# Stationary operand and PSUM output range of the pairwise dot-product matmuls

A Trainium2 kernel in raw Bass, reviewed for correctness before it was run.

## The reference

~~~python
import numpy as np
import jax
import jax.numpy as jnp
def _softmax(x, axis=-1):
    return jax.nn.softmax(x, axis=axis)
def _gelu(x):
    return jax.nn.gelu(x, approximate=True)
def _silu(x):
    return jax.nn.silu(x)
def _sigmoid(x):
    return jax.nn.sigmoid(x)
def _layernorm(x, axis=-1, eps=1e-05):
    m = jnp.mean(x, axis=axis, keepdims=True)
    v = jnp.var(x, axis=axis, keepdims=True)
    return (x - m) / jnp.sqrt(v + eps)
def _scatter_add(tgt, idx, src, axis=0):
    return tgt.at[idx].add(src)
def _segment_sum(src, seg, n):
    return jax.ops.segment_sum(src, seg, n)
kernel_name = 'mk_dlrm_tower_d1_rec_r8_2e50d0'
def setup_inputs(seed: int=0):
    np.random.seed(seed)
    _w = jnp.asarray
    def _rec_inputs():
        import jax
        import jax.numpy as jnp
        _tk = jax.random.key(seed)
        dense_ctx = jax.random.normal(jax.random.fold_in(_tk, 190), (2048, 16), jnp.float32)
        ids = jnp.stack([jax.random.randint(jax.random.fold_in(_tk, 200 + f), (2048,), 0, v, jnp.int32) for f, v in enumerate([1250, 12500, 1000, 1000, 1250, 1250, 1000, 1000, 1000, 125000, 12500, 12500, 1000, 12500, 1250, 12500, 1000, 1250, 1250, 1000, 12500, 1250, 1000, 12500, 1000, 12500, 1000])], axis=1)
        tbl_0 = 0.05 * jax.random.normal(jax.random.fold_in(_tk, 500 + 0), (1250, 128), jnp.float32)
        tbl_1 = 0.05 * jax.random.normal(jax.random.fold_in(_tk, 500 + 1), (12500, 128), jnp.float32)
        tbl_2 = 0.05 * jax.random.normal(jax.random.fold_in(_tk, 500 + 2), (1000, 128), jnp.float32)
        tbl_3 = 0.05 * jax.random.normal(jax.random.fold_in(_tk, 500 + 3), (1000, 128), jnp.float32)
        tbl_4 = 0.05 * jax.random.normal(jax.random.fold_in(_tk, 500 + 4), (1250, 128), jnp.float32)
        tbl_5 = 0.05 * jax.random.normal(jax.random.fold_in(_tk, 500 + 5), (1250, 128), jnp.float32)
        tbl_6 = 0.05 * jax.random.normal(jax.random.fold_in(_tk, 500 + 6), (1000, 128), jnp.float32)
        tbl_7 = 0.05 * jax.random.normal(jax.random.fold_in(_tk, 500 + 7), (1000, 128), jnp.float32)
        tbl_8 = 0.05 * jax.random.normal(jax.random.fold_in(_tk, 500 + 8), (1000, 128), jnp.float32)
        tbl_9 = 0.05 * jax.random.normal(jax.random.fold_in(_tk, 500 + 9), (125000, 128), jnp.float32)
        tbl_10 = 0.05 * jax.random.normal(jax.random.fold_in(_tk, 500 + 10), (12500, 128), jnp.float32)
        tbl_11 = 0.05 * jax.random.normal(jax.random.fold_in(_tk, 500 + 11), (12500, 128), jnp.float32)
        tbl_12 = 0.05 * jax.random.normal(jax.random.fold_in(_tk, 500 + 12), (1000, 128), jnp.float32)
        tbl_13 = 0.05 * jax.random.normal(jax.random.fold_in(_tk, 500 + 13), (12500, 128), jnp.float32)
        tbl_14 = 0.05 * jax.random.normal(jax.random.fold_in(_tk, 500 + 14), (1250, 128), jnp.float32)
        tbl_15 = 0.05 * jax.random.normal(jax.random.fold_in(_tk, 500 + 15), (12500, 128), jnp.float32)
        tbl_16 = 0.05 * jax.random.normal(jax.random.fold_in(_tk, 500 + 16), (1000, 128), jnp.float32)
        tbl_17 = 0.05 * jax.random.normal(jax.random.fold_in(_tk, 500 + 17), (1250, 128), jnp.float32)
        tbl_18 = 0.05 * jax.random.normal(jax.random.fold_in(_tk, 500 + 18), (1250, 128), jnp.float32)
        tbl_19 = 0.05 * jax.random.normal(jax.random.fold_in(_tk, 500 + 19), (1000, 128), jnp.float32)
        tbl_20 = 0.05 * jax.random.normal(jax.random.fold_in(_tk, 500 + 20), (12500, 128), jnp.float32)
        tbl_21 = 0.05 * jax.random.normal(jax.random.fold_in(_tk, 500 + 21), (1250, 128), jnp.float32)
        tbl_22 = 0.05 * jax.random.normal(jax.random.fold_in(_tk, 500 + 22), (1000, 128), jnp.float32)
        tbl_23 = 0.05 * jax.random.normal(jax.random.fold_in(_tk, 500 + 23), (12500, 128), jnp.float32)
        tbl_24 = 0.05 * jax.random.normal(jax.random.fold_in(_tk, 500 + 24), (1000, 128), jnp.float32)
        tbl_25 = 0.05 * jax.random.normal(jax.random.fold_in(_tk, 500 + 25), (12500, 128), jnp.float32)
        tbl_26 = 0.05 * jax.random.normal(jax.random.fold_in(_tk, 500 + 26), (1000, 128), jnp.float32)
        _rk = jax.random.fold_in(_tk, 7)
        W_top1 = 0.0521996 * jax.random.normal(jax.random.fold_in(_tk, 801), (367, 512), jnp.float32)
        W_top2 = 0.0441942 * jax.random.normal(jax.random.fold_in(_tk, 802), (512, 256), jnp.float32)
        W_top3 = 0.0625 * jax.random.normal(jax.random.fold_in(_tk, 803), (256, 1), jnp.float32)
        b_top1 = jnp.zeros((512,), jnp.float32)
        b_top2 = jnp.zeros((256,), jnp.float32)
        return (dense_ctx, ids, tbl_0, tbl_1, tbl_2, tbl_3, tbl_4, tbl_5, tbl_6, tbl_7, tbl_8, tbl_9, tbl_10, tbl_11, tbl_12, tbl_13, tbl_14, tbl_15, tbl_16, tbl_17, tbl_18, tbl_19, tbl_20, tbl_21, tbl_22, tbl_23, tbl_24, tbl_25, tbl_26, W_top1, b_top1, W_top2, b_top2, W_top3)
    dense_ctx, ids, tbl_0, tbl_1, tbl_2, tbl_3, tbl_4, tbl_5, tbl_6, tbl_7, tbl_8, tbl_9, tbl_10, tbl_11, tbl_12, tbl_13, tbl_14, tbl_15, tbl_16, tbl_17, tbl_18, tbl_19, tbl_20, tbl_21, tbl_22, tbl_23, tbl_24, tbl_25, tbl_26, W_top1, b_top1, W_top2, b_top2, W_top3 = _rec_inputs()
    def _L0_rec_setup():
        import jax, jax.numpy as jnp
        import numpy as np
        def _tri_indices(num_feas):
            return np.array([i * num_feas + j for j in range(1, num_feas) for i in range(j)], dtype=np.int32)
        key = jax.random.key(seed)
        batch, num_feas, embed_dim = (2048, 27, 128)
        inputs = jax.random.normal(key, (batch, num_feas, embed_dim), dtype=jnp.float32)
        return {'inputs': inputs, 'num_feas': num_feas}
    _L0_rec_all = _L0_rec_setup()
    _L0_rec_in = {k: v for k, v in _L0_rec_all.items() if k in ()}
    del _L0_rec_all
    return {'dense_ctx': dense_ctx, 'ids': ids, 'tbl_0': tbl_0, 'tbl_1': tbl_1, 'tbl_2': tbl_2, 'tbl_3': tbl_3, 'tbl_4': tbl_4, 'tbl_5': tbl_5, 'tbl_6': tbl_6, 'tbl_7': tbl_7, 'tbl_8': tbl_8, 'tbl_9': tbl_9, 'tbl_10': tbl_10, 'tbl_11': tbl_11, 'tbl_12': tbl_12, 'tbl_13': tbl_13, 'tbl_14': tbl_14, 'tbl_15': tbl_15, 'tbl_16': tbl_16, 'tbl_17': tbl_17, 'tbl_18': tbl_18, 'tbl_19': tbl_19, 'tbl_20': tbl_20, 'tbl_21': tbl_21, 'tbl_22': tbl_22, 'tbl_23': tbl_23, 'tbl_24': tbl_24, 'tbl_25': tbl_25, 'tbl_26': tbl_26, 'W_top1': W_top1, 'b_top1': b_top1, 'W_top2': W_top2, 'b_top2': b_top2, 'W_top3': W_top3}
def reference(dense_ctx, ids, tbl_0, tbl_1, tbl_2, tbl_3, tbl_4, tbl_5, tbl_6, tbl_7, tbl_8, tbl_9, tbl_10, tbl_11, tbl_12, tbl_13, tbl_14, tbl_15, tbl_16, tbl_17, tbl_18, tbl_19, tbl_20, tbl_21, tbl_22, tbl_23, tbl_24, tbl_25, tbl_26, W_top1, b_top1, W_top2, b_top2, W_top3):
    import jax
    import jax.numpy as jnp
    def _L0_rec_ref(inputs, num_feas):
        import jax, jax.numpy as jnp
        import numpy as np
        def _tri_indices(num_feas):
            return np.array([i * num_feas + j for j in range(1, num_feas) for i in range(j)], dtype=np.int32)
        dot = jnp.einsum('bnd,bmd->bnm', inputs, inputs)
        idx = jnp.asarray(_tri_indices(num_feas))
        flat = dot.reshape(inputs.shape[0], num_feas * num_feas)
        return flat[:, idx]
    e = jnp.stack([tbl_0[ids[:, 0]], tbl_1[ids[:, 1]], tbl_2[ids[:, 2]], tbl_3[ids[:, 3]], tbl_4[ids[:, 4]], tbl_5[ids[:, 5]], tbl_6[ids[:, 6]], tbl_7[ids[:, 7]], tbl_8[ids[:, 8]], tbl_9[ids[:, 9]], tbl_10[ids[:, 10]], tbl_11[ids[:, 11]], tbl_12[ids[:, 12]], tbl_13[ids[:, 13]], tbl_14[ids[:, 14]], tbl_15[ids[:, 15]], tbl_16[ids[:, 16]], tbl_17[ids[:, 17]], tbl_18[ids[:, 18]], tbl_19[ids[:, 19]], tbl_20[ids[:, 20]], tbl_21[ids[:, 21]], tbl_22[ids[:, 22]], tbl_23[ids[:, 23]], tbl_24[ids[:, 24]], tbl_25[ids[:, 25]], tbl_26[ids[:, 26]]], axis=1)
    z = _L0_rec_ref(e, 27)
    z = z.reshape(z.shape[0], -1)
    h = jnp.concatenate([z, dense_ctx], axis=1)
    h = jnp.maximum(h @ W_top1 + b_top1, 0.0)
    h = jnp.maximum(h @ W_top2 + b_top2, 0.0)
    y = h @ W_top3
    return y
_drawn_inputs = setup_inputs
def setup_inputs(seed=0):
    import zlib
    import numpy as np
    out = dict(_drawn_inputs(seed))
    spreads = {'b_top1': (0.0, 0.1), 'b_top2': (0.0, 0.1)}
    factors = {}
    for name, (base, spread) in spreads.items():
        noise = np.random.default_rng([zlib.crc32(name.encode()), seed]).standard_normal(out[name].shape)
        drawn = base * np.exp(spread * noise) if base else spread * noise
        out[name] = jnp.asarray(drawn.astype(out[name].dtype))
    for name, factor in factors.items():
        out[name] = (out[name] * factor).astype(out[name].dtype)
    return out
~~~

## The kernel before

This version passed the check below.

~~~python
import concourse.bass as bass
from concourse import mybir
from contextlib import ExitStack
P = 128
BATCH, D = 2048, 128
FEATURES = 27
DENSE = 16
SIZES = [1250, 12500, 1000, 1000, 1250, 1250, 1000, 1000, 1000, 125000, 12500, 12500, 1000, 12500, 1250,
         12500, 1000, 1250, 1250, 1000, 12500, 1250, 1000, 12500, 1000, 12500, 1000]
ONEHOT = [2, 3, 6, 7, 8, 12, 16, 19]
GATHERED = [f for f in range(FEATURES) if f not in ONEHOT]
SLOTS = GATHERED + ONEHOT
NG, NO = len(GATHERED), len(ONEHOT)
DMA_RING = 6144
BLK = 256
BLOCKS = BATCH // BLK
TILES = BLK // P
QUAD = 4
NQ = BLK // QUAD
PAD = P // QUAD
VOCAB = 1000
CHUNKS = 8
VP = VOCAB // CHUNKS
HALF = CHUNKS // 2
GROUPS = [range(a, min(a + 4, NG)) for a in range(0, NG, 4)]
NGR = len(GROUPS)
IDB_LOADS = [range(0, 4), range(4, NO)]
PAIRS_OH = [range(a, min(a + 2, NO)) for a in range(0, NO, 2)]
NPO = len(PAIRS_OH)
QUADS_BANK = 4
UNIT_BANKS = 2
UNIT_Q = QUADS_BANK * UNIT_BANKS
UNITS = NQ // UNIT_Q
UNITS_TILE = UNITS // TILES
SQ = PAD * FEATURES
H1, H2 = 512, 256
M1, M2 = H1 // P, H2 // P
MLP_STEPS = M1 + M2 + 1
STRIDE = FEATURES + 1
KMAX = 13
I_CHUNKS = [(0, 9), (9, 18), (18, 26)]
DENSE_HALF = DENSE // 2
DENSE_AT = 9 * KMAX
FAR_AT = 8 * KMAX
BIAS_AT = FAR_AT + 13
K_ROWS = [DENSE_AT + DENSE_HALF, DENSE_AT + DENSE_HALF, BIAS_AT + 1]
GROUPS_AT = [([0], []), ([1], []), ([2], []), ([3], [4])]
assert len(GROUPS_AT) == UNITS_TILE and sum(len(a) + len(z) for a, z in GROUPS_AT) == NGR
FEATURES_AT = [[0], [1], [2], [3], [4], [5], [6], [7]]
LAYER_AT = {5: 1, 6: 2, 7: 3}
SPLIT_AT = {4: [0], 5: [1, 2]}
LAST_SPLIT_AT = {5: [0, 1, 2]}
AHEAD_HI = 4
LAST_PIECES = [(0, 5), (5, 8)]
assert sum(FEATURES_AT, []) == list(range(NO)) and len(FEATURES_AT) == UNITS
def build(nc, ids_gather, ids_onehot, dense, tables, w1, b1, w2, b2, w3, y):
    f32, f32r, i32 = mybir.dt.float32, mybir.dt.float32r, mybir.dt.int32
    ALU = mybir.AluOpType
    ACT = mybir.ActivationFunctionType
    dots_dram = nc.dram_tensor("dots_dram", (BLOCKS, SQ, QUAD, NQ), f32).ap()
    with ExitStack() as ctx:
        def sb(name, shape, dt):
            return ctx.enter_context(nc.sbuf_tensor(name, shape, dt))
        def pb(name, shape):
            return ctx.enter_context(nc.psum_tensor(name, shape, f32))
        def sem(name):
            return ctx.enter_context(nc.semaphore(name))
        tab_hi = sb("tab_hi", [P, NO, CHUNKS, D], f32r)
        tab_lo = sb("tab_lo", [P, NO, CHUNKS, D], f32r)
        emb = sb("emb", [P, 2, BLK, PAD], f32)
        rows = sb("rows", [P, TILES, NG, D], f32)
        idx = sb("idx", [P, 2 * TILES, NG], i32)
        idb = sb("idb", [P, NO, BLK], i32)
        mask = sb("mask", [P, 2, HALF, BLK], f32r)
        dots = sb("dots", [P, 2, FEATURES, NQ], f32)
        zT = sb("zT", [P, 3, BLK], f32)
        z_hi = sb("z_hi", [P, 3, BLK], f32r)
        z_lo = sb("z_lo", [P, 3, BLK], f32r)
        w1_hi = sb("w1_hi", [P, 3, H1], f32r)
        w1_lo = sb("w1_lo", [P, 3, H1], f32r)
        w2_hi = sb("w2_hi", [P, M1, H2], f32r)
        w2_lo = sb("w2_lo", [P, M1, H2], f32r)
        w3_sb = sb("w3_sb", [P, M2], f32)
        b2_sb = sb("b2_sb", [P, M2], f32)
        h1_hi = sb("h1_hi", [P, M1, BLK], f32r)
        h1_lo = sb("h1_lo", [P, M1, BLK], f32r)
        h2 = sb("h2", [P, M2, BLK], f32)
        y_sb = sb("y_sb", [1, BLK], f32)
        ident = sb("ident", [P, P], f32)
        cmp_i = sb("cmp_i", [P, CHUNKS], i32)
        cmp = sb("cmp", [P, CHUNKS], f32)
        late = emb[0:VP, 1, :, :].rearrange("p b s -> p (b s)")
        staged = [late[:, f * CHUNKS * D:(f + 1) * CHUNKS * D] for f in range(NO)]
        w1_staged = dots[:, 1, :, :].rearrange("p j g -> p (j g)")[:, 0:3 * H1].rearrange(
            "p (c n) -> p c n", c=3)
        w2_staged = [zT[:, c, :] for c in range(3)] + [h2[:, 0, :]]
        tile_ps = pb("tile_ps", [P, 512])
        onehot_ps = pb("onehot_ps", [P, 512])
        dots_ps = pb("dots_ps", [P, 2, UNIT_BANKS, 512])
        mlp_ps = pb("mlp_ps", [P, 2, 512])
        table_in = [sem(f"table_in{f}") for f in range(NO)]
        idx_in = [sem(f"idx_in{k}") for k in range(2 * TILES)]
        idb0_in = [sem(f"idb0_in{f}") for f in range(NO)]
        idb_in = [sem(f"idb_in{k}") for k in range(len(IDB_LOADS))]
        weights_in = sem("weights_in")
        gathered = [[sem(f"gathered{q}_{g}") for g in range(NGR)] for q in range(TILES)]
        ident_zeroed = sem("ident_zeroed")
        ident_ready = sem("ident_ready")
        cmp_iota = sem("cmp_iota")
        cmp_ready = sem("cmp_ready")
        hi_ready = sem("hi_ready")
        lo_ready = sem("lo_ready")
        pads_zero = sem("pads_zero")
        mask_ready = sem("mask_ready")
        mask_used = sem("mask_used")
        tile_ps_full = sem("tile_ps_full")
        tile_ps_empty = sem("tile_ps_empty")
        onehot_ps_empty = sem("onehot_ps_empty")
        dots_ps_full = sem("dots_ps_full")
        dots_ps_empty_v = sem("dots_ps_empty_v")
        dots_ps_empty_s = sem("dots_ps_empty_s")
        mlp_ps_full = sem("mlp_ps_full")
        mlp_ps_empty = sem("mlp_ps_empty")
        dots_out = [sem(f"dots_out{k}") for k in range(2)]
        z_in = [sem(f"z_in{c}") for c in range(3)]
        dense_in = sem("dense_in")
        z_split = sem("z_split")
        z_hi_ready = sem("z_hi_ready")
        w1_in = sem("w1_in")
        w1_hi_ready = sem("w1_hi_ready")
        w1_lo_ready = sem("w1_lo_ready")
        w2_hi_ready = sem("w2_hi_ready")
        w2_lo_ready = sem("w2_lo_ready")
        ones_ready = sem("ones_ready")
        h1_hi_ready = sem("h1_hi_ready")
        h1_split = sem("h1_split")
        MLP_CREDIT, DOTS_CREDIT, Y_CREDIT = M2 + 1, 1, 1
        dots_stored = sem("dots_stored")
        y_stored = sem("y_stored")
        y_out = [sem(f"y_out{k}") for k in range(2)]
        block = ctx.enter_context(nc.Block())
        def run_blocks(engine, step):
            step(0, 0, 0)
            with engine.Fori(0, BLOCKS // 2 - 1) as pair:
                step(2 * pair + 1, 1, pair)
                step(2 * pair + 2, 0, pair + 1)
            step(BLOCKS - 1, 1, BLOCKS // 2 - 1)
        def empty_dots(copy, engine, b, parity, u, samples, empty):
            engine.wait_ge(dots_ps_full, UNITS * b + u + 1)
            a, z = PAD * samples[0], PAD * (samples[-1] + 1)
            copy(dots[a:z, parity, :, u * UNIT_Q:(u + 1) * UNIT_Q],
                 dots_ps[a:z, u % 2, 0, 0:UNIT_Q * FEATURES].rearrange("p (c j) -> p j c", c=UNIT_Q)
                 ).then_inc(empty, 1)
        def is_int(x, v):
            return isinstance(x, int) and x == v
        @block.sync
        def _(sp):
            sp.sem_inc(dots_stored, DOTS_CREDIT)
            sp.sem_inc(y_stored, Y_CREDIT)
            def load_idx(b, parity):
                for q in range(TILES):
                    k = parity * TILES + q
                    sp.dma_start(idx[:, k, :], ids_gather[:, bass.ds((b * TILES + q) * NG, NG)]
                                 ).then_inc(idx_in[k], 16)
            def load_first_idb(f):
                sp.dma_start(idb[:, f, :],
                             ids_onehot[f:f + 1, 0:BLK].broadcast_to([P, BLK])
                             ).then_inc(idb0_in[f], 16)
            def load_idb(b, k):
                a, z = IDB_LOADS[k].start, IDB_LOADS[k].stop
                sp.dma_start(idb[:, a:z, :],
                             ids_onehot[a:z, bass.ds(b * BLK, BLK)].rearrange("(o f) b -> o f b", o=1
                                                                             ).broadcast_to([P, z - a, BLK])
                             ).then_inc(idb_in[k], 16)
            def store_y(b, parity):
                sp.wait_ge(mlp_ps_empty, MLP_CREDIT * (b + 2))
                sp.dma_start(y[0:1, bass.ds(b * BLK, BLK)], y_sb[0:1, :]).then_inc(y_out[parity], 16)
            def load_weights():
                row = 0
                for c, rows_in in enumerate(K_ROWS[:2] + [BIAS_AT]):
                    sp.dma_start(w1_staged[0:rows_in, c, :], w1[row:row + rows_in, :]).then_inc(w1_in, 16)
                    row += rows_in
                sp.dma_start(w1_staged[BIAS_AT:BIAS_AT + 1, 2, :], b1).then_inc(w1_in, 16)
                for c in range(M1):
                    sp.dma_start(w2_staged[c], w2[c * P:(c + 1) * P, :]).then_inc(weights_in, 16)
                sp.dma_start(w3_sb[:, :], w3).then_inc(weights_in, 16)
                sp.dma_start(b2_sb[:, :], b2).then_inc(weights_in, 16)
            load_idx(0, 0)
            load_first_idb(0)
            for f in range(NO):
                for a, z in ((0, 112), (112, VP)):
                    sp.dma_start(staged[f][a:z, :],
                                 tables[ONEHOT[f]].rearrange("(p c) d -> p (c d)", c=CHUNKS)[a:z, :]
                                 ).then_inc(table_in[f], 16)
                if f < NO - 1:
                    load_first_idb(f + 1)
            load_idx(1, 1)
            load_weights()
            for k, load in enumerate(IDB_LOADS):
                sp.wait_ge(mask_ready, 2 * load.stop)
                load_idb(1, k)
            def step(b, parity, nth):
                last = is_int(b, BLOCKS - 1)
                if not last:
                    for k, load in enumerate(IDB_LOADS):
                        sp.wait_ge(mask_ready, 2 * (NO * (b + 1) + load.stop))
                        load_idb(b + 2, k)
                        if k == 0:
                            sp.wait_ge(tile_ps_full, TILES * NGR * (b + 1))
                            load_idx(b + 2, parity)
                pieces = LAST_PIECES if last else [(0, UNITS)]
                for a, z in pieces:
                    sp.wait_ge(dots_ps_empty_v, UNITS * b + z)
                    sp.wait_ge(dots_ps_empty_s, UNITS * b + z)
                    sp.dma_start(dots_dram[bass.ds(b, 1), :, :, a * UNIT_Q:z * UNIT_Q].rearrange(
                        "o r s g -> s (o r) g"), dots[:, parity, :, a * UNIT_Q:z * UNIT_Q]
                        ).then_inc(dots_out[parity], 16)
                if is_int(b, 0):
                    sp.wait_ge(ones_ready, 1)
                else:
                    sp.wait_ge(z_split, 3 * b)
                sp.dma_start(zT[DENSE_AT:DENSE_AT + DENSE_HALF, 0:2, :],
                             dense[:, bass.ds(b * BLK, BLK)].rearrange("(c p) x -> p c x", c=2)
                             ).then_inc(dense_in, 16)
                sp.wait_ge(dots_out[parity], 16 * (nth + len(pieces)))
                flat = dots_dram[bass.ds(b, 1), 0:STRIDE * 26, :, :].rearrange(
                    "o (i c) s g -> (o i) c (s g)", c=STRIDE)
                for c, (a, z) in enumerate(I_CHUNKS):
                    sp.dma_start(zT[0:(z - a) * KMAX, c, :], flat[a:z, 1:KMAX + 1, :]).then_inc(z_in[c], 16)
                sp.dma_start(zT[FAR_AT:FAR_AT + 13, 2, :], flat[0:13, KMAX + 1, :]).then_inc(z_in[2], 16)
                sp.sem_inc(dots_stored, 1)
                if not is_int(b, 0):
                    store_y(b - 1, 1 - parity)
                    sp.wait_ge(y_out[1 - parity], 16 * (nth + (1 if parity == 1 else 0)))
                    sp.sem_inc(y_stored, 1)
            run_blocks(sp, step)
            store_y(BLOCKS - 1, 1)
            for k in range(2):
                sp.wait_ge(y_out[k], 16 * (BLOCKS // 2))
            for k, load in enumerate(IDB_LOADS):
                sp.wait_ge(idb_in[k], 16 * BLOCKS)
            for q in range(TILES):
                sp.wait_ge(idx_in[q], 16 * (BLOCKS // 2 + 1))
        @block.gpsimd
        def _(pool):
            nc.gpsimd.iota(cmp_i[:, :], pattern=[[1, CHUNKS]], base=0, channel_multiplier=CHUNKS
                           ).then_inc(cmp_iota, 1)
            nc.gpsimd.memset(ident[:, :], 0.0).then_inc(ident_zeroed, 1)
            pool.wait_ge(ident_zeroed, 1)
            nc.gpsimd.affine_select(out=ident[:, :], in_=ident[:, :], compare_op=ALU.not_equal, fill=1.0,
                                    base=0, pattern=[[-1, P]], channel_multiplier=1).then_inc(ident_ready, 1)
            groups_read = pool.alloc_register("groups_read")
            idx_count = [pool.alloc_register(f"idx_count{k}") for k in range(2)]
            pool.reg_mov(groups_read, 1)
            for reg in idx_count:
                pool.reg_mov(reg, 16)
            def step(b, parity, nth):
                for q in range(TILES):
                    k = parity * TILES + q
                    for g, group in enumerate(GROUPS):
                        pool.wait_ge(ident_ready, 1)
                        if g == 0:
                            pool.wait_ge(idx_in[k], idx_count[parity])
                        if not is_int(b, 0):
                            pool.wait_ge(tile_ps_full, groups_read)
                            pool.reg_add(groups_read, groups_read, 1)
                        for r in group:
                            nc.gpsimd.indirect_dma_start(
                                rows[:, q, r, :], None, tables[GATHERED[r]][:, :],
                                bass.IndirectOffsetOnAxis(idx[:, k, r:r + 1], 0)).then_inc(gathered[q][g], 16)
                pool.reg_add(idx_count[parity], idx_count[parity], 16)
            run_blocks(pool, step)
        @block.scalar
        def _(act):
            act.sem_inc(mlp_ps_empty, MLP_CREDIT)
            def empty_onehot(b, parity, v):
                a, z = PAIRS_OH[v].start, PAIRS_OH[v].stop
                act.wait_ge(mask_used, 2 * (NO * b + z))
                nc.scalar.copy(emb[:, parity, :, NG + a:NG + z],
                               onehot_ps[:, 0:(z - a) * BLK].rearrange("p (k b) -> p b k", k=z - a)
                               ).then_inc(onehot_ps_empty, 1)
            def empty_group(b, parity, q, g):
                act.wait_ge(tile_ps_full, NGR * (TILES * b + q) + g + 1)
                k = len(GROUPS[g])
                nc.scalar.copy(emb[:, parity, q * P:(q + 1) * P, GROUPS[g][0]:GROUPS[g][0] + k],
                               tile_ps[:, 0:k * P].rearrange("p (k b) -> p b k", k=k)
                               ).then_inc(tile_ps_empty, 1)
            def empty_next_group(b, parity, q, g, last):
                if q == 0:
                    empty_group(b, parity, 1, g)
                elif not last:
                    empty_group(b + 1, 1 - parity, 0, g)
            def relu1(b):
                for k in range(M1 // 2):
                    act.wait_ge(mlp_ps_full, MLP_STEPS * b + 2 * k + 2)
                    nc.scalar.activation(h1_hi[:, 2 * k:2 * k + 2, :].rearrange("p m b -> p (m b)"),
                                         mlp_ps[:, k, :], ACT.Relu).then_inc(h1_hi_ready, 1)
            def relu2(b):
                for m in range(M2):
                    act.wait_ge(mlp_ps_full, MLP_STEPS * b + M1 + m + 1)
                    nc.scalar.activation(h2[:, m, :], mlp_ps[:, m, 0:BLK], ACT.Relu, bias=b2_sb[:, m:m + 1]
                                         ).then_inc(mlp_ps_empty, 1)
            def empty_y(b, parity):
                act.wait_ge(mlp_ps_full, MLP_STEPS * b + MLP_STEPS)
                nc.scalar.copy(y_sb[0:1, :].rearrange("p (g s) -> p g s", s=QUAD),
                               mlp_ps[0:1, 0, 0:BLK].rearrange("p (s g) -> p g s", s=QUAD)
                               ).then_inc(mlp_ps_empty, 1)
            def split_hi(f):
                act.wait_ge(table_in[f], 32)
                nc.scalar.copy(tab_hi[0:VP, f, :, :].rearrange("p c d -> p (c d)"), staged[f]
                               ).then_inc(hi_ready, 1)
            for f in range(AHEAD_HI):
                split_hi(f)
            for f in range(1, NO):
                if f % 2 == 1 or f == NO - 1:
                    empty_onehot(0, 0, f // 2)
                if f - 1 < NGR:
                    empty_group(0, 0, 0, f - 1)
                if f - 1 + AHEAD_HI < NO:
                    split_hi(f - 1 + AHEAD_HI)
            act.wait_ge(w1_in, 16 * 4)
            for c in range(3):
                moved = nc.scalar.copy(w1_hi[0:K_ROWS[c], c, :], w1_staged[0:K_ROWS[c], c, :])
            moved.then_inc(w1_hi_ready, 1)
            def step(b, parity, nth):
                first, last = is_int(b, 0), is_int(b, BLOCKS - 1)
                act.wait_ge(dots_stored, b)
                for u in range(UNITS):
                    q, i = u // UNITS_TILE, u % UNITS_TILE
                    before, after = GROUPS_AT[i]
                    if first and u == 1:
                        act.wait_ge(weights_in, 16 * (M1 + 2))
                        act.wait_ge(pads_zero, 1)
                        for c in range(M1):
                            moved = nc.scalar.copy(w2_hi[:, c, :], w2_staged[c])
                        moved.then_inc(w2_hi_ready, 1)
                    late = i == UNITS_TILE - 1 and not last
                    if not late:
                        empty_dots(nc.scalar.copy, act, b, parity, u, (2, 3), dots_ps_empty_s)
                    for g in before:
                        empty_next_group(b, parity, q, g, last)
                    for f in FEATURES_AT[u]:
                        if not last and (f % 2 == 1 or f == NO - 1):
                            empty_onehot(b + 1, 1 - parity, f // 2)
                    for g in after:
                        empty_next_group(b, parity, q, g, last)
                    if late:
                        empty_dots(nc.scalar.copy, act, b, parity, u, (2, 3), dots_ps_empty_s)
                    if not first:
                        layer = (None if last else LAYER_AT.get(u))
                        if layer == 1:
                            relu1(b - 1)
                        if layer == 2:
                            relu2(b - 1)
                        if layer == 3:
                            act.wait_ge(y_stored, b)
                            empty_y(b - 1, 1 - parity)
                if first:
                    act.wait_ge(w1_lo_ready, 1)
                    act.wait_ge(w2_lo_ready, 1)
            run_blocks(act, step)
            relu1(BLOCKS - 2)
            relu2(BLOCKS - 2)
            act.wait_ge(y_stored, BLOCKS - 1)
            empty_y(BLOCKS - 2, 0)
            relu1(BLOCKS - 1)
            relu2(BLOCKS - 1)
            act.wait_ge(y_stored, BLOCKS)
            empty_y(BLOCKS - 1, 1)
        @block.vector
        def _(dve):
            nc.vector.memset(emb[:, 0, :, FEATURES:PAD], 0.0)
            dve.wait_ge(cmp_iota, 1)
            nc.vector.tensor_copy(cmp[:, :], cmp_i[:, :]).then_inc(cmp_ready, 1)
            dve.wait_ge(cmp_ready, 1)
            def masks(b, f):
                if is_int(b, 0):
                    dve.wait_ge(idb0_in[f], 16)
                for k, load in enumerate(IDB_LOADS):
                    if f == load.start and not is_int(b, 0):
                        dve.wait_ge(idb_in[k], 16 * b)
                for h in range(2):
                    n = 2 * (NO * b + f) + h
                    if not (isinstance(n, int) and n < 2):
                        dve.wait_ge(mask_used, n - 1)
                    for c in range(HALF):
                        at = h * HALF + c
                        made = nc.vector.tensor_scalar(mask[0:VP, h, c, :], idb[0:VP, f, :],
                                                       cmp[0:VP, at:at + 1], None, ALU.is_equal)
                    made.then_inc(mask_ready, 1)
            def split_z(b, chunks):
                for c in chunks:
                    if c == 0:
                        dve.wait_ge(dense_in, 16 * (b + 1))
                    dve.wait_ge(z_in[c], (32 if c == 2 else 16) * (b + 1))
                    nc.vector.tensor_copy(z_hi[0:K_ROWS[c], c, :], zT[0:K_ROWS[c], c, :]).then_inc(z_hi_ready, 1)
                    dve.wait_ge(z_hi_ready, 3 * b + c + 1)
                    nc.vector.tensor_tensor(z_lo[0:K_ROWS[c], c, :], zT[0:K_ROWS[c], c, :],
                                            z_hi[0:K_ROWS[c], c, :].bitcast(f32), ALU.subtract
                                            ).then_inc(z_split, 1)
            def split_lo(f):
                dve.wait_ge(hi_ready, f + 1)
                nc.vector.tensor_tensor(
                    tab_lo[0:VP, f, :, :].rearrange("p c d -> p (c d)"), staged[f],
                    tab_hi[0:VP, f, :, :].rearrange("p c d -> p (c d)").bitcast(f32),
                    ALU.subtract).then_inc(lo_ready, 1)
            def split_w1():
                dve.wait_ge(w1_hi_ready, 1)
                for c in range(3):
                    made = nc.vector.tensor_tensor(w1_lo[0:K_ROWS[c], c, :], w1_staged[0:K_ROWS[c], c, :],
                                                   w1_hi[0:K_ROWS[c], c, :].bitcast(f32), ALU.subtract)
                made.then_inc(w1_lo_ready, 1)
                dve.wait_ge(w1_lo_ready, 1)
            def split_w2():
                dve.wait_ge(w2_hi_ready, 1)
                for c in range(M1):
                    made = nc.vector.tensor_tensor(w2_lo[:, c, :], w2_staged[c],
                                                   w2_hi[:, c, :].bitcast(f32), ALU.subtract)
                made.then_inc(w2_lo_ready, 1)
                dve.wait_ge(w2_lo_ready, 1)
                nc.vector.memset(zT[BIAS_AT // 32 * 32:P, 2, :], 1.0).then_inc(ones_ready, 1)
            def split_h1(b):
                for k in range(M1 // 2):
                    dve.wait_ge(h1_hi_ready, M1 // 2 * b + k + 1)
                    lo, hi = [t[:, 2 * k:2 * k + 2, :].rearrange("p m b -> p (m b)") for t in (h1_lo, h1_hi)]
                    nc.vector.scalar_tensor_tensor(lo, mlp_ps[:, k, :], 0.0, hi.bitcast(f32), ALU.max,
                                                   ALU.subtract).then_inc(h1_split, 1)
            masks(0, 0)
            for f in range(NO):
                split_lo(f)
                if f > 0:
                    masks(0, f)
            dve.wait_ge(lo_ready, NO)
            nc.vector.memset(emb[:, 1, :, FEATURES:PAD], 0.0).then_inc(pads_zero, 1)
            def step(b, parity, nth):
                first, last = is_int(b, 0), is_int(b, BLOCKS - 1)
                dve.wait_ge(dots_stored, b)
                for u in range(UNITS):
                    if not last:
                        for f in FEATURES_AT[u]:
                            masks(b + 1, f)
                    empty_dots(nc.vector.tensor_copy, dve, b, parity, u, (0, 1), dots_ps_empty_v)
                    if first and u == 1:
                        split_w1()
                    if first and u == 3:
                        split_w2()
                    if not first:
                        chunks = (LAST_SPLIT_AT if last else SPLIT_AT).get(u)
                        if chunks:
                            split_z(b - 1, chunks)
                        if not last and LAYER_AT.get(u) == 2:
                            split_h1(b - 1)
            run_blocks(dve, step)
            split_h1(BLOCKS - 2)
            split_z(BLOCKS - 1, [0, 1, 2])
            split_h1(BLOCKS - 1)
        @block.tensor
        def _(pe):
            def onehot(b, f):
                if f % 2 == 0 and not (is_int(b, 0) and f == 0):
                    pe.wait_ge(onehot_ps_empty, NPO * b + f // 2)
                out = onehot_ps[:, f % 2 * BLK:(f % 2 + 1) * BLK]
                for h in range(2):
                    pe.wait_ge(mask_ready, 2 * (NO * b + f) + h + 1)
                    for c in range(HALF):
                        at = h * HALF + c
                        nc.tensor.matmul(out, tab_hi[0:VP, f, at, :], mask[0:VP, h, c, :],
                                         start=(at == 0), stop=False)
                        done = nc.tensor.matmul(out, tab_lo[0:VP, f, at, :], mask[0:VP, h, c, :],
                                                start=False, stop=(at == CHUNKS - 1))
                    done.then_inc(mask_used, 1)
            def tile_group(b, q, g):
                n = NGR * (TILES * b + q) + g
                if not is_int(n, 0):
                    pe.wait_ge(tile_ps_empty, n)
                pe.wait_ge(gathered[q][g], 16 * len(GROUPS[g]) * (b + 1))
                for i, r in enumerate(GROUPS[g]):
                    done = nc.tensor.transpose(tile_ps[:, i * P:(i + 1) * P], rows[:, q, r, :], ident[:, :])
                done.then_inc(tile_ps_full, 1)
            def dot_unit(b, parity, u):
                n = UNITS * b + u
                if not (isinstance(n, int) and n < 2):
                    pe.wait_ge(dots_ps_empty_v, n - 1)
                    pe.wait_ge(dots_ps_empty_s, n - 1)
                for i in range(UNIT_Q):
                    for s in range(QUAD):
                        at = (u * UNIT_Q + i) * QUAD + s
                        done = nc.tensor.matmul(
                            dots_ps[PAD * s:PAD * (s + 1), u % 2, 0, i * FEATURES:(i + 1) * FEATURES],
                            emb[:, parity, at, :], emb[:, parity, at, 0:FEATURES], start=True, stop=True)
                done.then_inc(dots_ps_full, 1)
            def product(out, w_hi, w_lo, x_hi, x_lo, first, last):
                nc.tensor.matmul(out, w_hi, x_hi, start=first, stop=False)
                nc.tensor.matmul(out, w_lo, x_hi, start=False, stop=False)
                return nc.tensor.matmul(out, w_hi, x_lo, start=False, stop=last)
            def layer1(b):
                pe.wait_ge(mlp_ps_empty, MLP_CREDIT * (b + 1))
                for m in range(M1):
                    for c in range(3):
                        if m == 0:
                            pe.wait_ge(z_split, 3 * b + c + 1)
                        k, cols = K_ROWS[c], slice(m * P, (m + 1) * P)
                        done = product(mlp_ps[:, m // 2, m % 2 * BLK:(m % 2 + 1) * BLK],
                                       w1_hi[0:k, c, cols], w1_lo[0:k, c, cols],
                                       z_hi[0:k, c, :], z_lo[0:k, c, :], c == 0, c == 2)
                    done.then_inc(mlp_ps_full, 1)
            def layer2(b):
                for m in range(M2):
                    for c in range(M1):
                        if m == 0 and c % 2 == 0:
                            pe.wait_ge(h1_split, M1 // 2 * b + c // 2 + 1)
                        cols = slice(m * P, (m + 1) * P)
                        done = product(mlp_ps[:, m, 0:BLK], w2_hi[:, c, cols], w2_lo[:, c, cols],
                                       h1_hi[:, c, :], h1_lo[:, c, :], c == 0, c == M1 - 1)
                    done.then_inc(mlp_ps_full, 1)
            def layer3(b):
                for c in range(M2):
                    pe.wait_ge(mlp_ps_empty, MLP_CREDIT * (b + 1) + c + 1)
                    done = nc.tensor.matmul(mlp_ps[0:1, 0, 0:BLK], w3_sb[:, c:c + 1], h2[:, c, :],
                                            start=(c == 0), stop=(c == M2 - 1))
                done.then_inc(mlp_ps_full, 1)
            for f in range(NO):
                pe.wait_ge(lo_ready, f + 1)
                onehot(0, f)
                if f == 1:
                    pe.wait_ge(ident_ready, 1)
                if 0 <= f - 1 < NGR:
                    tile_group(0, 0, f - 1)
            def step(b, parity, nth):
                first, last = is_int(b, 0), is_int(b, BLOCKS - 1)
                def next_tile_group(q, g):
                    if q == 0:
                        tile_group(b, 1, g)
                    elif not last:
                        tile_group(b + 1, 0, g)
                for u in range(UNITS):
                    q, i = u // UNITS_TILE, u % UNITS_TILE
                    if i == 0:
                        pe.wait_ge(tile_ps_empty, NGR * (TILES * b + q + 1))
                        pe.wait_ge(onehot_ps_empty, NPO * (b + 1))
                    before, after = GROUPS_AT[i]
                    late = i == UNITS_TILE - 1 and not last
                    if not late:
                        dot_unit(b, parity, u)
                    for g in before:
                        next_tile_group(q, g)
                    if not last:
                        for f in FEATURES_AT[u]:
                            onehot(b + 1, f)
                    for g in after:
                        next_tile_group(q, g)
                    if late:
                        dot_unit(b, parity, u)
                    if not first:
                        layer = (None if last else LAYER_AT.get(u))
                        if layer == 1:
                            layer1(b - 1)
                        if layer == 2:
                            layer2(b - 1)
                        if layer == 3:
                            layer3(b - 1)
                if first:
                    pe.wait_ge(weights_in, 16 * (M1 + 2))
                    pe.wait_ge(w1_lo_ready, 1)
                    pe.wait_ge(w2_lo_ready, 1)
                    pe.wait_ge(pads_zero, 1)
            run_blocks(pe, step)
            layer1(BLOCKS - 2)
            layer2(BLOCKS - 2)
            layer3(BLOCKS - 2)
            layer1(BLOCKS - 1)
            layer2(BLOCKS - 1)
            layer3(BLOCKS - 1)
def pair_column(a, c):
    i, j = min(a, c), max(a, c)
    return j * (j - 1) // 2 + i
def layer1_rows():
    pairs = FEATURES * (FEATURES - 1) // 2
    def pair(row):
        return pair_column(SLOTS[row // FEATURES], SLOTS[row % FEATURES])
    order = []
    for c, (a, z) in enumerate(I_CHUNKS):
        order += [pair(STRIDE * i + k) for i in range(a, z) for k in range(1, KMAX + 1)]
        if c < 2:
            order += [pairs + c * DENSE_HALF + i for i in range(DENSE_HALF)]
    order += [pair(STRIDE * i + KMAX + 1) for i in range(13)]
    return order
def kernel(**inputs):
    import numpy as _np
    import concourse.bacc as _bacc
    from concourse import mybir as _mybir
    from concourse.bass_utils import run_bass_kernel_spmd as _run
    nc = _bacc.Bacc("TRN2", target_bir_lowering=False, num_devices=1,
                     dynamic_dma_scratch_size=DMA_RING)
    ids = _np.asarray(inputs["ids"])
    more_ids = _np.concatenate([ids, ids[:BLK]])
    arrays = {
        "ids_gather": more_ids.reshape(-1, P, FEATURES)[:, :, GATHERED].transpose(1, 0, 2).reshape(P, -1),
        "ids_onehot": more_ids[:, ONEHOT].T,
        "dense": _np.asarray(inputs["dense_ctx"]).reshape(BLOCKS, NQ, QUAD, DENSE).transpose(
            3, 0, 2, 1).reshape(DENSE, BATCH),
        "w1": _np.asarray(inputs["W_top1"])[layer1_rows(), :],
        "b1": _np.asarray(inputs["b_top1"]).reshape(1, H1),
        "w2": _np.asarray(inputs["W_top2"]),
        "b2": _np.asarray(inputs["b_top2"]).reshape(M2, P).T,
        "w3": _np.asarray(inputs["W_top3"]).reshape(M2, P).T,
    }
    for f in range(FEATURES):
        arrays[f"tbl_{f}"] = _np.asarray(inputs[f"tbl_{f}"])
    arrays = {k: _np.ascontiguousarray(v) for k, v in arrays.items()}
    aps = {k: nc.dram_tensor(k, v.shape, _mybir.dt.from_np(v.dtype), kind="ExternalInput").ap()
           for k, v in arrays.items()}
    y = nc.dram_tensor("y", (1, BATCH), _mybir.dt.float32, kind="ExternalOutput").ap()
    build(nc, aps["ids_gather"], aps["ids_onehot"], aps["dense"], [aps[f"tbl_{f}"] for f in range(FEATURES)],
          aps["w1"], aps["b1"], aps["w2"], aps["b2"], aps["w3"], y)
    r = _run(nc, [arrays], core_ids=[0])
    return r.results[0]["y"].reshape(BATCH, 1)
~~~

## The change

Each sample's 27 slot embeddings are multiplied against each other on TensorE, with four samples placed in the four 32-partition column tiles of one PSUM bank. The stationary operand used to be the padded 32-column block, of which five columns are zero. The change loads only the 27 real slots as weights and writes only the 27 partitions that hold real dot products. It drops the padding work from every weight load, and layouts, semaphores and evacuation stay as they are.

~~~diff
--- before.py
+++ after.py
@@ -485,10 +485,10 @@
                 for i in range(UNIT_Q):
                     for s in range(QUAD):
                         at = (u * UNIT_Q + i) * QUAD + s
                         done = nc.tensor.matmul(
-                            dots_ps[PAD * s:PAD * (s + 1), u % 2, 0, i * FEATURES:(i + 1) * FEATURES],
-                            emb[:, parity, at, :], emb[:, parity, at, 0:FEATURES], start=True, stop=True)
+                            dots_ps[PAD * s:PAD * s + FEATURES, u % 2, 0, i * FEATURES:(i + 1) * FEATURES],
+                            emb[:, parity, at, 0:FEATURES], emb[:, parity, at, 0:FEATURES], start=True, stop=True)
                 done.then_inc(dots_ps_full, 1)
             def product(out, w_hi, w_lo, x_hi, x_lo, first, last):
                 nc.tensor.matmul(out, w_hi, x_hi, start=first, stop=False)
                 nc.tensor.matmul(out, w_lo, x_hi, start=False, stop=False)
~~~

## The check

The check is the build for the chip, then a run in the instruction-level simulator with its race detector on. The run must end, and the outputs must be finite and agree with the reference within bounds. The ways it can end:

A. it passes
B. a data race: two accesses to the same memory (SBUF, PSUM or DRAM) that nothing orders, a PSUM bank conflict among them
C. a semaphore race: a wait that different increments can meet, or an increment or clear that is not ordered with a wait and can change what the wait sees
D. deadlock or hang: instructions wait on each other for ever, whether the build finds the cycle, the simulator stops, or the run times out
E. NaN or inf turns up in an output or on the way
F. wrong values: finite, but they differ from the reference by more than the check allows
G. a read of memory that was never written or still holds another tile's data, or an access out of bounds
H. the build refuses the kernel: no space, an operand or instruction that the hardware rules do not allow, or a check of the builder such as low-precision accumulation
I. the chip stops the program with an error

## The review, before the run

The diff touches only `dot_unit`. Its output shrinks from `PAD * s:PAD * (s + 1)` to `PAD * s:PAD * s + FEATURES`, and its stationary operand from 32 to 27 columns.

**Shapes and placement (safe).** The stationary operand is [128, 27], the moving operand [128, 27] and the output [27, 27], so they agree. Output starts stay at 0, 32, 64 and 96. An M below 32 is already used by `layer3`, which writes one partition. Eight groups of 27 columns make 216 fp32, inside one bank.

**Accumulation bits (safe).** Every dot matmul is a complete group with `start=True, stop=True`. The PSUM page of the Trainium skill says that such a start clears bits over the bank and the quadrants written. These are the same quadrants as before, and nothing accumulates on them.

**Semaphores (unchanged).** `dots_ps_full` still rises once per unit, and `empty_dots` waits for `UNITS * b + u + 1`. PE waits for `n - 1` on both empty semaphores before unit n, which means unit n-2 has left that bank. No wait or increment was added or removed.

**Races and bank conflicts (unchanged).** VectorE takes partitions 0:64 and ScalarE 64:128, which are different quadrants. PE fills the other `u % 2` bank. The pad memsets of `emb` remain, now without a reader, and `pads_zero` is still awaited.

**PSUM coverage (least trust).** The producer shrank and the consumers did not. `empty_dots` has `a, z = PAD * samples[0], PAD * (samples[-1] + 1)` and copies `dots_ps[a:z, u % 2, 0, 0:UNIT_Q * FEATURES]`.

- VectorE reads partitions 0 to 63, but the matmuls write only 0–26 and 32–58.
- ScalarE reads 64 to 127, but only 64–90 and 96–122 are written.
- Partitions 27–31, 59–63, 91–95 and 123–127 have no writer at all: 20 partitions by 216 columns in each of the two banks.

No memset covers `dots_ps`. Its banks are not shared either, since `tile_ps`, `onehot_ps`, `dots_ps` and `mlp_ps` take 1 + 1 + 4 + 2 = 8 separate banks. A short matmul does not fill the rest of its quadrant: the same skill page says that the inactive partitions get the bit set and keep their data.

In the version before, the memsets `emb[:, 0, :, FEATURES:PAD]` and `emb[:, 1, :, FEATURES:PAD]` made the five pad columns zero. The 32-column matmul carried those zeros into PSUM, and that initialised these rows.

The bad read comes in block 0, unit 0, when either engine first evacuates. The simulator holds NaN there.

**Would the bad rows reach y?** No. The store writes all 128 partitions of `dots` to `dots_dram`, with row r = 27·i + j. The reload takes `0:STRIDE * 26`, which is rows 0 to 727. Slot row 27 begins at 729, so the pad rows are never fetched and the final numbers would be right. Wrong values are therefore unlikely. A pass would need the simulator to let two engine copies and a DMA carry unwritten data unchallenged.

**Rest of the data path (safe).** `zT` rows are fully covered: 117 + 8 = 125 for chunks 0 and 1, and 104 + 13 + 1 = 118 for chunk 2. The fp32 dot values are unchanged.

The remaining doubt is whether the stop is reported as an uninitialised read or as NaN on the way. The cause is the read of PSUM bytes that no instruction wrote. Narrowing the evacuation to 27 rows per sample, or zeroing both `dots_ps` banks once, would repair it.

Chances: A 8%, B 1%, C 1%, D 1%, E 27%, F 1%, G 57%, H 3%, I 1%.

Forecast: G.

## The result

The version read memory that it had not written, or went out of bounds.

~~~text
RuntimeError: Attempt to read data for psum tensor dots_ps (id: 3) accessed memory that's partially uninitialized
~~~

## Why

**The fault.** The change narrows the only writer of `dots_ps` and leaves its two readers as they were. `dot_unit` now writes `dots_ps[PAD * s:PAD * s + FEATURES, u % 2, 0, i * FEATURES:(i + 1) * FEATURES]` from the weights `emb[:, parity, at, 0:FEATURES]`. With PAD = 32 and FEATURES = 27, the four samples land on partitions 0–26, 32–58, 64–90 and 96–122.

`empty_dots` still takes `a, z = PAD * samples[0], PAD * (samples[-1] + 1)`. VectorE, with samples (0, 1), reads partitions 0–63. ScalarE, with (2, 3), reads 64–127. In each half, 54 of 64 partitions have been written and 10 have not. Over a bank that is 20 partitions of 216 columns without a writer, which fits "partially uninitialized" on `dots_ps`.

**Order of events.** In block 0, unit 0, PE issues UNIT_Q × QUAD = 8 × 4 = 32 matmuls into bank index `u % 2` = 0. The last one raises `dots_ps_full` to 1. Each `empty_dots` waits for `UNITS * b + u + 1` = 1 and then copies. Every wait is met and the read is still of bytes nobody wrote, so synchronisation plays no part. No memset touches `dots_ps`, so whichever engine copies first meets the gap. The message names neither the engine nor the instruction.

**Why the version before passed.** The two memsets of `emb[:, ..., FEATURES:PAD]` put zeros into the pad slots. The 32-column weights turned those zeros into zero rows in PSUM. The padding that the change drops was the initialisation of those rows.

**Repair.** No repair is shown. The smallest one the evidence supports is to put the two changed operands back: output `dots_ps[PAD * s:PAD * (s + 1), ...]` and stationary `emb[:, parity, at, :]`. That is the earlier version, which passed. It cures the fault, because every partition the copies read again has a writer.

To keep the narrow matmul, VectorE could zero `dots_ps[:, :, 0, 0:UNIT_Q * FEATURES]` once, beside its first `emb` memset and so ahead of the `lo_ready` increments that PE awaits. This is not run. Later matmuls write only their own 27 partitions, so by the PSUM page of the Trainium skill the data of the others would stay zero. Whether the simulator keeps counting those rows as written after a `start=True` matmul in the same quadrant is not settled.

Narrowing the copies alone would probably not be enough. Partitions of one operand step by one row, so each engine would need two copies per unit. The store in `block.sync` would still read all 128 partitions of `dots[:, parity, :, ...]`, including pad partitions that nothing then fills with dot products. That part is not run.

**What has nothing to do with it.** The moving operand, the PSUM bank index, all semaphores and the later layers are not involved. The reload takes rows 0 to 727 of `dots_dram`, below row 729 where slot 27 starts, so the pad rows do not reach `y`. That follows from the code. No output of the changed version was shown.

## On a chip

By the code, the pad rows should not matter to the result: they are copied to `dots` and `dots_dram`, but the reload stops before them, so `y` should not change. The PSUM page says a short matmul leaves the data of the inactive partitions as it was, so the copies would carry whatever those bytes held before the kernel ran; no chip run is shown.

## The review in hindsight

The forecast was right, in cause and in letter. The deciding step was to compare the writer's new range with the readers' unchanged one: "Partitions 27–31, 59–63, 91–95 and 123–127 have no writer at all". It then closed the ways out by finding no memset of `dots_ps` and no other tensor sharing its banks. Tracing the earlier zeros back through the `emb` pad memsets explained why the version before was clean.

There is a real flaw in the repair it offered: "Narrowing the evacuation to 27 rows per sample". It did not follow the data one step further in that sentence, although it had already noted that "The store writes all 128 partitions of `dots`". With narrowed copies alone, the pad partitions of `dots` would no longer be written by the copies and the store would still read them.

The 27% left on NaN was a fair doubt about which guard speaks first; the run shows that the check on reads does.

## What to carry to other kernels

When a matmul's output is narrowed to drop padding, list every reader of that PSUM range and compare partition ranges with numbers, since zero padding may have been what initialised the rows. A matmul with fewer than 32 output partitions does not fill its quadrant: the PSUM page says the inactive partitions keep their data. In this run the simulator refused the read of partly unwritten PSUM itself, so tracing that the values are later discarded does not make it pass. Follow the range on through copies and stores before choosing a repair.
